# Re-timing the Pool engine's record scatters for the last groups of the step pipeline

A Trainium2 kernel in raw Bass, reviewed for correctness before it was run.

## The reference

~~~python
import numpy as np
import jax
import jax.numpy as jnp
def _softmax(x, axis=-1):
    return jax.nn.softmax(x, axis=axis)
def _gelu(x):
    return jax.nn.gelu(x, approximate=True)
def _silu(x):
    return jax.nn.silu(x)
def _sigmoid(x):
    return jax.nn.sigmoid(x)
def _layernorm(x, axis=-1, eps=1e-05):
    m = jnp.mean(x, axis=axis, keepdims=True)
    v = jnp.var(x, axis=axis, keepdims=True)
    return (x - m) / jnp.sqrt(v + eps)
def _scatter_add(tgt, idx, src, axis=0):
    return tgt.at[idx].add(src)
def _segment_sum(src, seg, n):
    return jax.ops.segment_sum(src, seg, n)
kernel_name = 'mk_flamingo_gated_d1_seqx_r8_84c938'
def setup_inputs(seed: int=0):
    np.random.seed(seed)
    _w = jnp.asarray
    def _rec_inputs():
        import jax
        import jax.numpy as jnp
        _rk = jax.random.key(seed)
        x = -0.0002928 + 1 * jax.random.normal(jax.random.fold_in(_rk, 1), (32, 128, 128), jnp.float32)
        _lenS = 128 - jax.random.randint(jax.random.fold_in(_rk, 7), (32,), 0, max(1, 128 // 4) + 1, jnp.int32)
        _lenS2 = 128 - jax.random.randint(jax.random.fold_in(_rk, 8), (32,), 0, max(1, 128 // 4) + 1, jnp.int32)
        _ctx_1024P = jax.random.normal(jax.random.fold_in(_rk, 11), (32, 16, 128), jnp.float32)
        _ctx_1024c = jax.random.dirichlet(jax.random.fold_in(_rk, 511), 0.3 * jnp.ones((16,), jnp.float32), (32, 128))
        _ctx_1024t = jnp.einsum('bsk,bkd->bsd', _ctx_1024c, _ctx_1024P)
        _ctx_1024t = _ctx_1024t * jax.lax.rsqrt(jnp.mean(jnp.square(_ctx_1024t)) + 1e-12) * 0.953939
        ctx_1024 = -1.39393e-06 + 0.999914 * (_ctx_1024t + 0.3 * jax.random.normal(jax.random.fold_in(_rk, 611), (32, 128, 128), jnp.float32))
        _g = jax.random.normal(jax.random.fold_in(_rk, 9001), (2, 1), jnp.float32)
        _g = jnp.sign(_g) * jnp.maximum(jnp.abs(_g), 1.0) + (_g == 0) * 1.0
        g_xattn = _g[0]
        g_ffn = _g[1]
        return (x, ctx_1024, g_xattn, g_ffn)
    x, ctx_1024, g_xattn, g_ffn = _rec_inputs()
    def _L0_xattn_setup():
        import jax, jax.numpy as jnp
        import numpy as np
        DIM = 128
        HEADS = 16
        HEAD_DIM = DIM // HEADS
        SCALE = HEAD_DIM ** (-0.5)
        B, N, S = (2, 256, 256)
        def _slice_head(x, W_qkv, b_qkv, idx):
            b, l, _ = x.shape
            qkv = (x @ W_qkv + b_qkv).reshape(b, l, 3, HEADS, HEAD_DIM)
            return jnp.transpose(qkv[:, :, idx], (0, 2, 1, 3))
        key = jax.random.key(seed)
        ks = jax.random.split(key, 5)
        return {'query': jax.random.normal(ks[0], (B, N, DIM), dtype=jnp.float32), 'key': jax.random.normal(ks[1], (B, S, DIM), dtype=jnp.float32), 'value': jax.random.normal(ks[2], (B, S, DIM), dtype=jnp.float32), 'W_qkv': jax.random.normal(ks[3], (DIM, 3 * DIM), dtype=jnp.float32) * DIM ** (-0.5), 'b_qkv': jnp.zeros((3 * DIM,), dtype=jnp.float32), 'W_out': jax.random.normal(ks[4], (DIM, DIM), dtype=jnp.float32) * DIM ** (-0.5), 'b_out': jnp.zeros((DIM,), dtype=jnp.float32)}
    _L0_xattn_all = _L0_xattn_setup()
    _L0_xattn_in = {k: v for k, v in _L0_xattn_all.items() if k in ('W_qkv', 'b_qkv', 'W_out', 'b_out')}
    del _L0_xattn_all
    def _L0_ffn_setup():
        import jax, jax.numpy as jnp
        import numpy as np
        def _moe_forward(x, Wg, W1, b1, W2, b2):
            B, S, H = x.shape
            E = Wg.shape[1]
            tokens = x.reshape(-1, H)
            T = tokens.shape[0]
            C = -(-T // E)
            logits = tokens @ Wg
            gates = jax.nn.softmax(logits, axis=-1)
            idx = jnp.argmax(gates, axis=1)
            mask1 = jax.nn.one_hot(idx, E, dtype=gates.dtype)
            locations1 = jnp.cumsum(mask1, axis=0) - 1.0
            mask1 = mask1 * (locations1 < C).astype(gates.dtype)
            loc_s = jnp.sum(locations1 * mask1, axis=1).astype(jnp.int32)
            gates1 = jnp.sum(gates * mask1, axis=1)
            loc_oh = jax.nn.one_hot(loc_s, C, dtype=gates.dtype)
            dispatch = mask1[:, :, None] * loc_oh[:, None, :]
            combine = gates1[:, None, None] * dispatch
            expert_in = jnp.einsum('tec,th->ech', dispatch, tokens)
            hidden = jax.nn.relu(jnp.einsum('ech,ehf->ecf', expert_in, W1) + b1[:, None, :])
            expert_out = jnp.einsum('ecf,efh->ech', hidden, W2) + b2[:, None, :]
            out = jnp.einsum('tec,ech->th', combine, expert_out)
            return out.reshape(B, S, H)
        key = jax.random.key(seed)
        ks = jax.random.split(key, 6)
        B, S, H, F, E = (4, 256, 128, 512, 8)
        x = jax.random.normal(ks[0], (B, S, H), dtype=jnp.float32)
        Wg = jax.random.normal(ks[1], (H, E), dtype=jnp.float32) * (1.0 / np.sqrt(H))
        W1 = jax.random.normal(ks[2], (E, H, F), dtype=jnp.float32) * (1.0 / np.sqrt(H))
        b1 = jnp.zeros((E, F), dtype=jnp.float32)
        W2 = jax.random.normal(ks[3], (E, F, H), dtype=jnp.float32) * (1.0 / np.sqrt(F))
        b2 = jnp.zeros((E, H), dtype=jnp.float32)
        return {'x': x, 'Wg': Wg, 'W1': W1, 'b1': b1, 'W2': W2, 'b2': b2}
    _L0_ffn_all = _L0_ffn_setup()
    _L0_ffn_in = {k: v for k, v in _L0_ffn_all.items() if k in ('Wg', 'W1', 'b1', 'W2', 'b2')}
    del _L0_ffn_all
    return {'x': x, 'ctx_1024': ctx_1024, 'g_xattn': g_xattn, 'g_ffn': g_ffn, 'L0_xattn_W_qkv': _L0_xattn_in['W_qkv'], 'L0_xattn_b_qkv': _L0_xattn_in['b_qkv'], 'L0_xattn_W_out': _L0_xattn_in['W_out'], 'L0_xattn_b_out': _L0_xattn_in['b_out'], 'L0_ffn_Wg': _L0_ffn_in['Wg'], 'L0_ffn_W1': _L0_ffn_in['W1'], 'L0_ffn_b1': _L0_ffn_in['b1'], 'L0_ffn_W2': _L0_ffn_in['W2'], 'L0_ffn_b2': _L0_ffn_in['b2']}
def reference(x, ctx_1024, g_xattn, g_ffn, L0_xattn_W_qkv, L0_xattn_b_qkv, L0_xattn_W_out, L0_xattn_b_out, L0_ffn_Wg, L0_ffn_W1, L0_ffn_b1, L0_ffn_W2, L0_ffn_b2):
    import jax
    import jax.numpy as jnp
    def _L0_xattn_ref(query, key, value, W_qkv, b_qkv, W_out, b_out):
        import jax, jax.numpy as jnp
        import numpy as np
        DIM = 128
        HEADS = 16
        HEAD_DIM = DIM // HEADS
        SCALE = HEAD_DIM ** (-0.5)
        B, N, S = (2, 256, 256)
        def _slice_head(x, W_qkv, b_qkv, idx):
            b, l, _ = x.shape
            qkv = (x @ W_qkv + b_qkv).reshape(b, l, 3, HEADS, HEAD_DIM)
            return jnp.transpose(qkv[:, :, idx], (0, 2, 1, 3))
        q = _slice_head(query, W_qkv, b_qkv, 0)
        k = _slice_head(key, W_qkv, b_qkv, 1)
        v = _slice_head(value, W_qkv, b_qkv, 2)
        attn = jnp.einsum('bhnd,bhsd->bhns', q, k) * SCALE
        attn = jax.nn.softmax(attn, axis=-1)
        out = jnp.einsum('bhns,bhsd->bhnd', attn, v)
        out = jnp.transpose(out, (0, 2, 1, 3)).reshape(query.shape[0], query.shape[1], DIM)
        return out @ W_out + b_out
    def _L0_ffn_ref(x, Wg, W1, b1, W2, b2):
        import jax, jax.numpy as jnp
        import numpy as np
        def _moe_forward(x, Wg, W1, b1, W2, b2):
            B, S, H = x.shape
            E = Wg.shape[1]
            tokens = x.reshape(-1, H)
            T = tokens.shape[0]
            C = -(-T // E)
            logits = tokens @ Wg
            gates = jax.nn.softmax(logits, axis=-1)
            idx = jnp.argmax(gates, axis=1)
            mask1 = jax.nn.one_hot(idx, E, dtype=gates.dtype)
            locations1 = jnp.cumsum(mask1, axis=0) - 1.0
            mask1 = mask1 * (locations1 < C).astype(gates.dtype)
            loc_s = jnp.sum(locations1 * mask1, axis=1).astype(jnp.int32)
            gates1 = jnp.sum(gates * mask1, axis=1)
            loc_oh = jax.nn.one_hot(loc_s, C, dtype=gates.dtype)
            dispatch = mask1[:, :, None] * loc_oh[:, None, :]
            combine = gates1[:, None, None] * dispatch
            expert_in = jnp.einsum('tec,th->ech', dispatch, tokens)
            hidden = jax.nn.relu(jnp.einsum('ech,ehf->ecf', expert_in, W1) + b1[:, None, :])
            expert_out = jnp.einsum('ecf,efh->ech', hidden, W2) + b2[:, None, :]
            out = jnp.einsum('tec,ech->th', combine, expert_out)
            return out.reshape(B, S, H)
        return _moe_forward(x, Wg, W1, b1, W2, b2)
    x = x + jnp.tanh(g_xattn[0]) * _L0_xattn_ref(_layernorm(x, axis=-1), ctx_1024, ctx_1024, L0_xattn_W_qkv, L0_xattn_b_qkv, L0_xattn_W_out, L0_xattn_b_out)
    x = x + jnp.tanh(g_ffn[0]) * _L0_ffn_ref(_layernorm(x, axis=-1), L0_ffn_Wg, L0_ffn_W1, L0_ffn_b1, L0_ffn_W2, L0_ffn_b2)
    return x
_drawn_inputs = setup_inputs
def setup_inputs(seed=0):
    import zlib
    import numpy as np
    out = dict(_drawn_inputs(seed))
    spreads = {'L0_xattn_b_qkv': (0.0, 0.1),
     'L0_xattn_b_out': (0.0, 0.1),
     'L0_ffn_b1': (0.0, 0.36),
     'L0_ffn_b2': (0.0, 0.1)}
    factors = {}
    for name, (base, spread) in spreads.items():
        noise = np.random.default_rng([zlib.crc32(name.encode()), seed]).standard_normal(out[name].shape)
        drawn = base * np.exp(spread * noise) if base else spread * noise
        out[name] = jnp.asarray(drawn.astype(out[name].dtype))
    for name, factor in factors.items():
        out[name] = (out[name] * factor).astype(out[name].dtype)
    return out
~~~

## The kernel before

This version passed the check below.

Parts that the change does not touch are left out, as marked.

~~~python
import struct
from contextlib import ExitStack
import concourse.bass as bass
from concourse import mybir
F32 = mybir.dt.float32
BF16 = mybir.dt.bfloat16
U32 = mybir.dt.uint32
ALU = mybir.AluOpType
ACT = mybir.ActivationFunctionType
AX = mybir.AxisListType
P = 128
GB = 4
EPS = 1e-5
Q_PARTS = (0, 0, 0, 1, 1, 2)
K_PARTS = (0, 1, 2, 0, 1, 0)
REC = 2 * P + 2
ONES_B = struct.unpack("<f", struct.pack("<I", 0x3F803F80))[0]
def flamingo_kernel(nc, x, ctx_in, g_xattn, g_ffn, w_qkv, b_qkv, w_out, b_out, wg, w1, b1, w2, b2, consts, out):
    B, L, D = x.shape
    E, _, F = w1.shape
    T = B * L
    CAP = -(-T // E)
    DE = D + E
    HEADS = 16
    HD = D // HEADS
    HV = 32
    SCALE = float(HD) ** -0.5
    NG = B // GB
    GT = GB * L
    SLOTS = len(Q_PARTS)
    HALF = P // 2
    HH = HEADS // 2
    KR = HALF - 2
    FC = F // P
    ET = CAP // P
    NONE = 2 * T
    FIRST, LAST = -8, 4 * (NG - 1) + 11
    assert L == P and D == P and CAP == 4 * P and F == 4 * P and E == 8
    with ExitStack() as ctx:
        def sb(name, shape, dt=F32):
            return ctx.enter_context(nc.sbuf_tensor(name, shape, dt))
        def ps(name, banks=2):
            return ctx.enter_context(nc.psum_tensor(name, [P, banks, 512], F32))
        def sem(name):
            return ctx.enter_context(nc.semaphore(name))
        def sem2(name):
            return [sem(name + "0"), sem(name + "1")]
        rec_dram = nc.dram_tensor("rec_dram", (T, REC), F32).ap()
        S = ps("S")
        TS = ps("TS")
        O = ps("O", 1)
        M = ps("M", 1)
        X = ps("X")
# ... lines 54 to 136 left out
        s_zero, s_vset, s_tanh, s_pset, s_gain = sem("s_zero"), sem("s_vset"), sem("s_tanh"), sem("s_pset"), sem("s_gain")
        x_in = [sem(f"x_in{i}") for i in range(NG)]
        c_in, m_in = sem2("c_in"), sem2("m_in")
        q_in, k_in = [sem(f"q_in{i}") for i in range(3)], [sem(f"k_in{i}") for i in range(3)]
# ... lines 141 to 153 left out
        a_xn = sem("a_xn")
        v_rl, v_on, v_x1, v_st2, v_mv2, g_xn2 = sem("v_rl"), sem("v_on"), sem("v_x1"), sem("v_st2"), sem("v_mv2"), sem("g_xn2")
        v_lraw, v_ldif, v_route, v_mask, v_pos, v_place, v_slot = (sem("v_lraw"), sem("v_ldif"), sem("v_route"), sem("v_mask"),
                                                                sem("v_pos"), sem("v_place"), sem("v_slot"))
# ... lines 158 to 170 left out
        rec_v = rec_dram.rearrange("(e t p) c -> e p t c", t=ET, p=P)
        def is_batch(n):
            return 0 <= n < B
        def is_group(g):
            return 0 <= g < NG
        BATCH_TASKS = ("m", "at", "back", "oT")
        def x_tasks(c):
# ... lines 178 to 185 left out
            bank2 = [("m", c - 1), ("back", c - 4), ("oT", c - 4)]
            ok = lambda t: t is not None and (is_batch(t[1]) if t[0] in BATCH_TASKS else is_group(t[1]))
            return [[t for t in bank if ok(t)] for bank in (bank0, bank1, bank2)]
        before = {}
# ... lines 190 to 195 left out
        emptied = {"v": v_v, "cT": a_cT, "k": a_kf, "xl": v_xl, "pos": v_pos, "xT": a_xT, "q": a_qf,
                   "m": v_m, "at": v_x1, "back": v_on, "oT": a_oT}
        m_out = M[0:HEADS, 0, 0:P]
        back_out = M[:, 0, 0:2 * L]
# ... lines 200 to 216 left out
        ZEROED = 8
# ... lines 218 to 224 left out
        def _(sp):
# ... lines 226 to 249 left out
            def pack(H, lo, hi):
# ... lines 251 to 259 left out
                for i in range(lo, hi):
                    side, s = pieces[i]
                    part = (K_PARTS if side == "k" else Q_PARTS)[s]
                    if i % SLOTS == 0:
                        sp.wait_ge(a_k if side == "k" else a_q, H + 1)
                    elif part == 1:
                        sp.wait_ge(k_rest if side == "k" else q_rest, H + 1)
                    elif part == 2:
                        sp.wait_ge(k_split if side == "k" else q_split, H + 1)
                    dst = (kp if side == "k" else qp)[H % 3][s:P:HD, :, :]
                    src = parts[side == "k"][H % 2][:, part, :]
                    sp.dma_start(dst, src).then_inc((k_in if side == "k" else q_in)[H % 3], 16)
            def step(c):
                j, g = c % GB, c // GB
                loads, stores = j == 0 and is_group(g + 2), j == 0 and is_group(g - 2)
                if is_batch(c - 1):
                    n, p = c - 1, (c - 1) % 2
                    G = n // GB
                    t0 = (n % GB) * L
                    for i in range(2):
                        sp.wait_ge((a_m, v_m)[i], c)
                        sp.dma_start(qp[G % 3][KR + i:P:HALF, :, t0:t0 + L], mrow[p][:, i, :]).then_inc(m_in[p], 16)
                if is_group(g + 1):
                    if g + 1 == 0:
                        if j == 2:
                            pack(0, 0, 2 * SLOTS)
                    elif j < 3:
                        pack(g + 1, 4 * j, 4 * j + 4)
                if stores:
                    sp.wait_ge(v_x1, GB * (g - 2) + GB)
                    sl = bass.ds((g - 2) * GB, GB)
                    sp.dma_start(out_v[:, sl, :], rec[(g - 2) % 3][:, :, D:2 * D]).then_inc(x1_out[(g - 2) % 3], 16)
# ... lines 292 to 295 left out
                if c == -8:
                    late_loads()
                if j == 1 and 2 <= g + 3 < NG:
                    rows = slice((g + 3) * GB, (g + 4) * GB)
                    sp.dma_start(x_sb[:, rows, 0:D], x_v[:, rows, :]).then_inc(x_in[g + 3], 16)
# ... lines 301 to 312 left out
            for p in range(3):
                sp.wait_ge(sent[p], zeros_sent(p) + 16 * GB * len(range(p, NG, 3)))
            for e in range(2):
                load_xe(e)
# ... lines 317 to 330 left out
            for p in range(3):
                sp.wait_ge(x1_out[p], 16 * len(range(p, NG, 3)))
            for p in range(2):
                sp.wait_ge(fin_out[p], 16 * ET * (E // 2))
        @block.tensor
        def _(pe):
            def group_task(name, idx):
                bank_free(pe, name, idx)
                if name == "cT":
# ... lines 340 to 344 left out
                    mm.then_inc(p_cT, 1)
                elif name == "xT":
                    pe.wait_ge(a_xn, idx + 1)
                    for k in range(GB):
                        mm = nc.tensor.transpose(X[:, 0, k * L:(k + 1) * L], xn[:, k, :], ident)
                    mm.then_inc(p_xT, 1)
                elif name == "k":
                    pe.wait_ge(a_cT, idx + 1)
                    if idx == 0:
                        pe.wait_ge(s_vset, 1)
                    nc.tensor.matmul(X[:, 1, :], wk_dh[:], cT[idx % 2][:], start=True, stop=True).then_inc(p_k, 1)
                elif name == "q":
                    pe.wait_ge(a_xT, idx + 1)
                    nc.tensor.matmul(X[:, 0, :], wq_dh[:], xnT[idx % 2][:], start=True, stop=True).then_inc(p_q, 1)
                elif name == "v":
                    for k in range(GB):
                        mm = nc.tensor.matmul(X[:, 1, k * L:(k + 1) * L], cT[idx % 2][:, k * L:(k + 1) * L],
                                              wqkv[:, 2 * D:3 * D], start=True, stop=True)
                    mm.then_inc(p_v, 1)
                elif name == "xl":
                    if idx == 0:
                        pe.wait_ge(v_wgc, 1)
# ... lines 367 to 369 left out
                    mm.then_inc(p_xl, 1)
                elif name == "pos":
                    pe.wait_ge(v_mask, idx + 1)
                    nc.tensor.matmul(X[:, 1, 0:GB * E], before_b[:], mask[:].rearrange("p k e -> p (k e)"), start=True, stop=False)
# ... lines 374 to 422 left out
            def step(c):
# ... lines 424 to 426 left out
                at_q = {0: [t for t in groups if t[0] in ("v", "cT") or t[0] == "k" and j == 3], 1: [],
                        2: [t for t in groups if t[0] in ("xT", "q", "xl") or t[0] == "k" and j == 2],
                        3: [t for t in groups if t[0] == "pos"]}
                if is_batch(c):
                    scores(c, 0)
                if is_batch(c - 2):
                    shifted(c - 2, 0)
                if is_batch(c - 1):
                    bank_free(pe, "m", c - 1)
                    pe.wait_ge(v_red, 4 * c)
                    nc.tensor.transpose(m_out, negm[(c - 1) % 2][:], ident).then_inc(p_m, 1)
                for t in at_q[0]:
                    group_task(t[0], t[1])
                if is_batch(c - 5):
                    bank_free(pe, "at", c - 5)
                    pe.wait_ge(a_oT, c - 4)
                    nc.tensor.matmul(X[:, 0, 0:DE], onT[(c - 5) % 2][:], wout_g[:], start=True, stop=True).then_inc(p_at, 1)
                if is_batch(c - 3):
                    values(c - 3, 0, 0)
                if is_batch(c - 4):
                    bank_free(pe, "back", c - 4)
                    pe.wait_ge(a_O, c - 3)
                    for u in range(2):
                        mm = nc.tensor.transpose(back_out[:, u * L:(u + 1) * L], oraw[(c - 4) % 2][:, u * L:(u + 1) * L], ident)
                    mm.then_inc(p_back, 1)
                if is_batch(c - 3):
                    values(c - 3, 0, 1)
                if is_batch(c):
                    scores(c, 1)
                if is_batch(c - 2):
                    shifted(c - 2, 1)
                for t in at_q[2]:
                    group_task(t[0], t[1])
                if is_batch(c - 3):
                    values(c - 3, 1, 0)
                for t in at_q[3]:
                    group_task(t[0], t[1])
                if is_batch(c - 4):
                    bank_free(pe, "oT", c - 4)
                    pe.wait_ge(v_on, c - 3)
                    nc.tensor.transpose(oT_out, on[(c - 4) % 2][:], ident).then_inc(p_oT, 1)
                if is_batch(c - 3):
                    values(c - 3, 1, 1)
                if c == -6:
# ... lines 471 to 523 left out
        def _(act):
# ... lines 525 to 551 left out
            def step(c):
                j, g = c % GB, c // GB
                if is_batch(c - 4):
                    n = c - 4
                    act.wait_ge(p_O, n + 1)
                    if n >= 2:
                        act.wait_ge(p_back, n - 1)
                    nc.scalar.activation(oraw[n % 2][:], o_out, ACT.Copy).then_inc(a_O, 1)
                if is_batch(c - 2):
                    exps(c - 2, 0, 0)
                if is_batch(c - 1):
                    n = c - 1
                    act.wait_ge(p_m, n + 1)
                    if n >= 2:
                        act.wait_ge(m_in[n % 2], 32 * (n // 2))
                    nc.scalar.activation(mrow[n % 2][:, 0, :], m_out, ACT.Copy).then_inc(a_m, 1)
                if is_batch(c - 2):
                    exps(c - 2, 0, 1)
                if j == (2 if g + 2 else 1) and is_group(g + 2):
                    H = g + 2
# ... lines 572 to 575 left out
                if c == -6:
                    act.wait_ge(s_bias, 64)
                if j == (3 if g + 2 else 2) and is_group(g + 2):
                    proj(1, g + 2)
                    if g + 2 == 0:
                        first_part(1, 0)
                if j == 2 and is_group(g + 2) and g + 2 != 0:
                    normed1(g + 2, (2, 3)).then_inc(a_xn, 1)
                if c == -5:
                    act.wait_ge(s_vset, 2)
                if c == -4:
                    act.wait_ge(s_gain, 32)
                    nc.scalar.activation(tg[:], gains[:], ACT.Tanh).then_inc(s_tanh, 1)
                if j == 1 and is_group(g + 2) and g + 2 >= 2:
                    normed1(g + 2, (0, 1))
                if is_batch(c - 2):
                    exps(c - 2, 1, 0)
                    exps(c - 2, 1, 1)
                if j == 2 and is_group(g + 2):
                    H = g + 2
# ... lines 596 to 598 left out
                    nc.scalar.activation(xnT[H % 2][:], X[:, 0, :], ACT.Copy).then_inc(a_xT, 1)
                if j == 3 and is_group(g + 2):
                    proj(0, g + 2)
                if j == 3 and is_group(g + 2) and g + 2 != 0:
                    first_part(1, g + 2)
                if j == 3 and is_group(g + 2):
                    first_part(0, g + 2)
                if is_batch(c - 4):
                    n = c - 4
                    act.wait_ge(p_oT, n + 1)
# ... lines 609 to 611 left out
                if j == 1 and g + 2 == 0:
                    normed1(0, (0, 1, 2, 3)).then_inc(a_xn, 1)
                elif c == -3:
                    normed1(1, (0, 1))
                if j == 1 and is_group(g - 2):
                    G = g - 2
# ... lines 618 to 641 left out
        def _(dve):
            V = nc.vector
# ... lines 644 to 670 left out
            def residual(n):
# ... lines 672 to 674 left out
                if n % GB == 0 and G >= 3:
                    dve.wait_ge(sent[G % 3], zeros_sent(G % 3) + 16 * GB * (G // 3))
                    dve.wait_ge(x1_out[G % 3], 16 * (G // 3))
                V.tensor_tensor(row1, X[:, 0, 0:DE], x_sb[:, n, :], ALU.add).then_inc(v_x1, 1)
                dve.wait_ge(v_x1, n + 1)
                V.bn_stats(st2[:, n % GB, :], row1[:, 0:D]).then_inc(v_st2, 1)
            def moments2(G):
# ... lines 682 to 723 left out
            ROUTE = 4
            def route(G):
                def done(i):
                    dve.wait_ge(v_route, ROUTE * G + i)
                lgs = rec[G % 3][:, :, 2 * D:2 * D + E]
                dve.wait_ge(v_x1, GB * G + GB)
                if G >= 1:
                    dve.wait_ge(v_slot, G)
# ... lines 732 to 746 left out
                V.tensor_tensor(ldif[:], ldif[:], rs2[:, 1, :].unsqueeze(2).broadcast_to([P, GB, E]), ALU.mult).then_inc(v_ldif, 1)
            PLACE = 2
            def positions(G):
                dve.wait_ge(p_pos, G + 1)
                V.tensor_tensor(at_e[:].rearrange("p k e -> p (k e)"), X[:, 1, 0:GB * E],
                                mask[:].rearrange("p k e -> p (k e)"), ALU.mult).then_inc(v_pos, 1)
            def place(G):
                def done(i):
                    dve.wait_ge(v_place, PLACE * G + i)
                dve.wait_ge(v_pos, G + 1)
                dve.wait_ge(a_lexp, G + 1)
                V.tensor_reduce(loc[:], at_e[:], AX.X, ALU.add)
                V.tensor_reduce(lsum[:], lexp[:], AX.X, ALU.add).then_inc(v_place, 1)
                V.tensor_copy(rec[G % 3][:, :, 2 * D + 1], token_code[:, bass.ds(G * GB, GB)])
                done(1)
                V.tensor_scalar(over[:], loc[:], float(CAP), float(NONE), ALU.is_ge, ALU.mult)
                V.scalar_tensor_tensor(base[:], choice[:], float(CAP), loc[:], ALU.mult, ALU.add).then_inc(v_place, 1)
                V.reciprocal(rec[G % 3][:, :, 2 * D], lsum[:])
                done(2)
                V.tensor_tensor(slot[G % 3][:], base[:], over[:], ALU.add).then_inc(v_slot, 1)
            def ones_in(i):
                V.memset(kp[i][:].rearrange("p h n -> p (h n)").bitcast(F32), ONES_B).then_inc(v_pad, 1)
            def weights():
                dve.wait_ge(s_wqkv, 16)
                V.tensor_copy(wk_dh[:].rearrange("p (a d h) -> p a d h", a=2, d=HD),
                              wqkv[:, D:2 * D].rearrange("p (a h d) -> p a d h", a=2, d=HD))
                V.tensor_copy(wq_dh[:].rearrange("p (a d h) -> p a d h", a=2, d=HD),
                              wqkv[:, 0:D].rearrange("p (a h d) -> p a d h", a=2, d=HD)).then_inc(s_vset, 1)
            def step(c):
                j, g = c % GB, c // GB
                if j == 2 and is_group(g - 2):
                    positions(g - 2)
                if is_batch(c):
                    top(c, 0)
                if is_batch(c - 1):
                    lower_part(c - 1)
                if j == 1 and is_group(g):
                    value_rows(g)
                if is_batch(c - 5):
                    residual(c - 5)
                if is_batch(c - 4):
                    normalise(c - 4)
                if j == 0 and is_group(g - 2):
                    moments2(g - 2)
                if c == -7:
                    gathered1(0)
                if c == -7:
                    weights()
                if j == 1 and is_group(g + 2) and g + 2 >= 2:
                    offset1(g + 2)
                if is_batch(c):
                    top(c, 1)
                if j == 0 and is_group(g):
                    x_logits(g)
                if j == 0 and is_group(g - 2):
                    route(g - 2)
                if j == 1 and is_group(g - 2):
                    scaled(g - 2)
                if j == 2 and is_group(g - 2):
                    place(g - 2)
                if c == -6:
                    split(dve, V, 1, 0)
                    moments1(1)
                if c == -5:
                    gathered1(1)
                    split(dve, V, 0, 0)
                    offset1(1)
                if c == -8:
                    moments1(0)
                if j == 3 and is_group(g + 3) and g + 3 >= 2:
                    moments1(g + 3)
                    gathered1(g + 3)
                if c == -7:
                    offset1(0)
                if c == -7:
                    dve.wait_ge(s_bias, 64)
                    V.tensor_scalar(bq_s[:], bqk[:, 0:1], SCALE, None, ALU.mult).then_inc(s_vset, 1)
                    ones_in(1)
            ones_in(0)
            dve.wait_ge(s_cst, 16)
            for c in range(FIRST, LAST + 1):
                if c == -4:
                    ones_in(2)
                    V.tensor_copy(before_b[:], cst[:, P:2 * P])
                    V.memset(ones_b[:], 1.0)
                    V.memset(mask[:], 0.0)
                    V.memset(seen[:], 0.0)
                    dve.wait_ge(p_wm, 1)
                    dve.wait_ge(s_wg, 16)
                    V.tensor_tensor(wg_c[:], wg_sb[:], O[:, 0, 0:E], ALU.subtract).then_inc(v_wgc, 1)
                    dve.wait_ge(s_late, 48)
                    dve.wait_ge(s_tanh, 1)
                    V.tensor_scalar(wout_g[:, 0:D], wout[:], tg[:, 0:1], None, ALU.mult)
                    V.tensor_scalar(bout_g[:, 0:D], bout[:], tg[:, 0:1], None, ALU.mult).then_inc(s_vset, 1)
                step(c)
                if c == 0:
                    dve.wait_ge(p_wT, 1)
                    V.tensor_copy(outT[:].rearrange("p i n -> p (i n)"), O[:, 0, 0:2 * P]).then_inc(v_wT, 1)
                if c == 1:
                    dve.wait_ge(p_wl, 1)
                    V.tensor_copy(wout_g[:, D:DE], O[:, 0, 0:E])
                    V.tensor_copy(bout_g[:, D:DE], O[:, 0, E:2 * E]).then_inc(v_wl, 1)
            def relus(e):
                p = e % 2
                for f in (1, 3):
                    dve.wait_ge(p_H, 4 * e + f + 1)
                    if e >= 2 and f == 1:
                        dve.wait_ge(p_Y, e - 1)
                    if f == 1 and e < E - 1:
                        if e >= 1:
                            dve.wait_ge(v_H, 2 * e)
                        load_b1(e + 1)
                    V.tensor_scalar(hid[p][:, f, :], (O if f == 1 else M)[:, 0, :], b1_dve[p][:, 0, f:f + 1], 0.0, ALU.add, ALU.max).then_inc(v_H, 1)
            def load_b1(e):
                return V.tensor_copy(b1_dve[e % 2][:], b1_all[:, bass.ds(e, 1), :])
            def finish(e):
                p = e % 2
                dve.wait_ge(xr_in[p], 16 * (e // 2) + 16)
                if e >= 2:
                    dve.wait_ge(fin_out[p], 64 * (e // 2))
                V.tensor_scalar(gate2[p][:], xr[p][:, :, D], tg[:, 1:2], None, ALU.mult).then_inc(v_gate2, 1)
                V.tensor_scalar(tok[p][:], xr[p][:, :, D + 1], -1.0, float(NONE), ALU.mult, ALU.add).then_inc(v_tok, 1)
                dve.wait_ge(p_Y, e + 1)
                if e >= 1:
                    dve.wait_ge(v_fin, e)
                V.tensor_tensor(yb[:].rearrange("p (t n) -> p t n", n=D), X[:, p, :].rearrange("p (t n) -> p t n", n=D),
                                b2_all[:, bass.ds(e, 1), :].broadcast_to([P, ET, D]), ALU.add).then_inc(v_yb, 1)
                dve.wait_ge(v_yb, e + 1)
                for t in range(ET):
                    mm = V.scalar_tensor_tensor(fin[p][:, t, :], yb[:, t * D:(t + 1) * D], gate2[p][:, t:t + 1],
                                                xr[p][:, t, 0:D], ALU.mult, ALU.add)
                mm.then_inc(v_fin, 1)
            dve.wait_ge(b12_in, 32)
            load_b1(0).then_inc(v_b1, 1)
            dve.wait_ge(v_b1, 1)
            relus(0)
            for e in range(1, E):
                relus(e)
                finish(e - 1)
            finish(E - 1)
        @block.gpsimd
        def _(pool):
            G_ = nc.gpsimd
            def fence():
                return G_.tensor_tensor(fence_p[:], pool_c[:, 0, 0:1], pool_c[:, 0, 0:1], ALU.add).then_inc(g_fence, 1)
            def root(H, mv, rs, ready, e):
                pool.wait_ge(ready, H + 1)
                G_.tensor_tensor(rs[:, 0, :], mv[:, :, 1], pool_c[:, 0, :], ALU.add).then_inc(e, 1)
                pool.wait_ge(e, H + 1)
                return G_.tensor_tensor(rs[:, 1, :], rs[:, 0, :], pool_c[:, 1, :], ALU.pow)
            def norm2(G):
                to, spread = rec[G % 3][:, :, 0:D], [P, GB, D]
                if G >= 1:
                    pool.wait_ge(v_ldif, G)
                root(G, mv2, rs2, v_mv2, g_e2).then_inc(g_rs2, 1)
                G_.tensor_tensor(to, rec[G % 3][:, :, D:2 * D], mv2[:, :, 0:1].broadcast_to(spread), ALU.subtract).then_inc(g_sub2, 1)
                pool.wait_ge(g_rs2, G + 1)
                pool.wait_ge(g_sub2, G + 1)
                G_.tensor_tensor(to, to, rs2[:, 1, :].unsqueeze(2).broadcast_to(spread), ALU.mult).then_inc(g_xn2, 1)
            def scatter(G, k):
                p = G % 3
                if k == 0:
                    if G == 0:
                        for q in range(3):
                            pool.wait_ge(sent[q], zeros_sent(q))
                    pool.wait_ge(g_xn2, G + 1)
                    pool.wait_ge(v_slot, G + 1)
                    if G == NG - 1:
                        pool.wait_ge(g_fence, NG - 1)
                    fence()
                G_.indirect_dma_start(rec_dram, bass.IndirectOffsetOnAxis(slot[p][:, k:k + 1], 0), rec[p][:, k, 0:REC], None,
                                      bounds_check=T - 1, oob_is_err=False).then_inc(sent[p], 16)
            def step(c):
                j, g = c % GB, c // GB
                if j == 0 and is_group(g + 2) and g + 2 >= 2:
                    root(g + 2, mv1, rs1, v_mv1, g_e1).then_inc(g_rs1, 1)
                if j == 0 and is_group(g - 2):
                    norm2(g - 2)
                if c in (-7, -3):
                    root(g + 2, mv1, rs1, v_mv1, g_e1).then_inc(g_rs1, 1)
                if c == -7:
                    for i in (1, 2):
                        G_.memset(qp[i][:].rearrange("p h n -> p (h n)").bitcast(F32), 0.0).then_inc(g_pad, 1)
                for i in ((c - 1,) if 0 <= c - 1 < ZEROED else ()):
                    zero_records(i)
                if j == 1 and is_group(g + 1) and g + 1 != 0:
                    split(pool, G_, 0, g + 1)
                if j == 2 and is_group(g):
                    H = g
                    pool.wait_ge(a_xn, H + 1)
                    pool.wait_ge(v_xl, H + 1)
                    if H == 0:
                        pool.wait_ge(v_wl, 1)
                    rows = x_sb[:, H * GB:(H + 1) * GB, :]
                    G_.tensor_tensor(rows, rows, bout_g[:].unsqueeze(1).broadcast_to([P, GB, DE]), ALU.add).then_inc(g_xb, 1)
                if j == 3 and is_group(g + 2) and g + 2 != 0:
                    split(pool, G_, 1, g + 2)
                if j == 3 and g - 2 == NG - 1:
                    for k in range(GB):
                        scatter(NG - 1, k)
                elif j == 3 and is_group(g - 2):
                    scatter(g - 2, 0)
                elif j < 3 and is_group(g - 3):
                    if is_batch(c - 5):
                        pool.wait_ge(v_x1, c - 4)
                    scatter(g - 3, j + 1)
            def zero_records(i):
                pool.dma_start(rec_dram[i * (T // ZEROED):(i + 1) * (T // ZEROED), :].rearrange("(p a) c -> p a c", p=P),
                               zeros[:].unsqueeze(1).broadcast_to([P, T // P // ZEROED, REC])).then_inc(sent[i % 3], 16)
            G_.memset(mean_w[:], 1.0 / D).then_inc(g_mean, 1)
            G_.memset(pool_c[:, 0, :], EPS)
            G_.memset(pool_c[:, 1, :], -0.5).then_inc(s_pset, 1)
            G_.memset(zeros[:], 0.0).then_inc(s_zero, 1)
            pool.wait_ge(s_zero, 1)
            for i in range(2):
                G_.memset(vals[i][:], 0.0).then_inc(g_zero, 1)
            pool.wait_ge(g_zero, 2)
            for i in range(2):
                for a in range(2):
                    one = a * (HV // 2) + HD
                    G_.memset(vals[i][:, :, a * HH:(a + 1) * HH, one:one + 1], 1.0).then_inc(g_vals, 1)
            pool.wait_ge(s_pset, 1)
            run_steps(step)
            def rows_out(e):
                p = e % 2
                pool.wait_ge(v_fin, e + 1)
                pool.wait_ge(v_tok, e + 1)
                pool.wait_ge(g_fence, NG + e)
                fence()
                for t in range(ET):
                    G_.indirect_dma_start(out_rows, bass.IndirectOffsetOnAxis(tok[p][:, t:t + 1], 0), fin[p][:, t, :], None,
                                          bounds_check=T - 1, oob_is_err=False).then_inc(fin_out[p], 16)
            for p in range(3):
                pool.wait_ge(x1_out[p], 16 * len(range(p, NG, 3)))
            for e in range(E):
                rows_out(e)
_INS = ['x', 'ctx_1024', 'g_xattn', 'g_ffn', 'L0_xattn_W_qkv', 'L0_xattn_b_qkv', 'L0_xattn_W_out', 'L0_xattn_b_out',
        'L0_ffn_Wg', 'L0_ffn_W1', 'L0_ffn_b1', 'L0_ffn_W2', 'L0_ffn_b2']
def kernel(**inputs):
    import numpy as _np
    import concourse.bacc as _bacc
    from concourse import mybir as _mybir
    from concourse.bass_utils import run_bass_kernel_spmd as _run
    nc = _bacc.Bacc("TRN2", target_bir_lowering=False, num_devices=1)
    arrays, args = {}, []
    for name in _INS:
        a = _np.ascontiguousarray(inputs[name])
        arrays[f"in_{name}_dram"] = a
        args.append(nc.dram_tensor(f"in_{name}_dram", a.shape, _mybir.dt.from_np(a.dtype), kind="ExternalInput").ap())
    n_b, n_e, n_k = inputs['x'].shape[0], inputs['L0_ffn_Wg'].shape[1], GB
    tokens = _np.arange(n_b * P, dtype=_np.float32).reshape(n_b, P).T
    consts = _np.concatenate([_np.eye(P), _np.triu(_np.ones((P, P)), 1),
                              _np.tile(_np.arange(n_e), (P, n_k)), 2 * n_b * P - tokens], axis=1).astype(_np.float32)
    arrays["in_consts_dram"] = consts
    args.append(nc.dram_tensor("in_consts_dram", consts.shape, _mybir.dt.float32, kind="ExternalInput").ap())
    shape = tuple(inputs['x'].shape)
    args.append(nc.dram_tensor("out_0_dram", shape, _mybir.dt.float32, kind="ExternalOutput").ap())
    flamingo_kernel(nc, *args)
    r = _run(nc, [arrays], core_ids=[0])
    return r.results[0]["out_0_dram"]
~~~

## The change

The record scatters on the Pool queue are normally spread one batch row per step over four steps, starting one step after a group's slots are computed. For the second-to-last group the change issues them earlier, two in the step where its slots become ready and two in the next. Its records then reach DRAM sooner, and the expert phase after the loop waits less. The pacing wait on `v_x1` loses its `is_batch` guard, because the remaining one-per-step scatters all fall where that batch exists.

~~~diff
--- before.py
+++ after.py
@@ -943,13 +943,15 @@
                     split(pool, G_, 1, g + 2)
                 if j == 3 and g - 2 == NG - 1:
                     for k in range(GB):
                         scatter(NG - 1, k)
+                elif j >= 2 and g - 2 == NG - 2:
+                    for k in range(GB // 2):
+                        scatter(NG - 2, (j - 2) * (GB // 2) + k)
                 elif j == 3 and is_group(g - 2):
                     scatter(g - 2, 0)
-                elif j < 3 and is_group(g - 3):
-                    if is_batch(c - 5):
-                        pool.wait_ge(v_x1, c - 4)
+                elif j < 3 and is_group(g - 3) and g - 3 < NG - 2:
+                    pool.wait_ge(v_x1, c - 4)
                     scatter(g - 3, j + 1)
             def zero_records(i):
                 pool.dma_start(rec_dram[i * (T // ZEROED):(i + 1) * (T // ZEROED), :].rearrange("(p a) c -> p a c", p=P),
                                zeros[:].unsqueeze(1).broadcast_to([P, T // P // ZEROED, REC])).then_inc(sent[i % 3], 16)
~~~

## The check

The check is the build for the chip, then a run in the instruction-level simulator with its race detector on. The run must end, and the outputs must be finite and agree with the reference within bounds. The ways it can end:

A. it passes
B. a data race: two accesses to the same memory (SBUF, PSUM or DRAM) that nothing orders, a PSUM bank conflict among them
C. a semaphore race: a wait that different increments can meet, or an increment or clear that is not ordered with a wait and can change what the wait sees
D. deadlock or hang: instructions wait on each other for ever, whether the build finds the cycle, the simulator stops, or the run times out
E. NaN or inf turns up in an output or on the way
F. wrong values: finite, but they differ from the reference by more than the check allows
G. a read of memory that was never written or still holds another tile's data, or an access out of bounds
H. the build refuses the kernel: no space, an operand or instruction that the hardware rules do not allow, or a check of the builder such as low-precision accumulation
I. the chip stops the program with an error

## The review, before the run

Constants: B=32, GB=4, NG=8, and steps run c=-8..39 with `j, g = c % GB, c // GB`. The edit only alters which `scatter(G, k)` runs in which Pool step. The main question is whether all 32 pairs are still issued, each once.

**Schedule before.** For G<7, k=0 ran at c=4G+11 and k=1..3 at c=4G+12..4G+14. Group 7 ran all four at c=39.

**Schedule after.**
- Groups 0 to 4: k=0 at 4G+11 (c=11..27), k=1..3 through c=4·4+14=30. At those steps g is at most 7, so `g - 2 == NG - 2` (g=8) is never true. Complete.
- Group 5, k=0: c=31, j=3, g=7. The new test needs g=8, so `scatter(5, 0)` runs.
- Group 5, k=1 and 2: c=32 and 33, g=8, j=0 and 1. `j >= 2` is false and `g - 3 < NG - 2` is 5<6, so both run.
- Group 5, k=3 is due at c=34, j=2, g=8. The chain first reaches `elif j >= 2 and g - 2 == NG - 2`, which is true. It issues `scatter(6, 0)` and `scatter(6, 1)`, and the later `elif j < 3 and is_group(g - 3) and g - 3 < NG - 2` is not evaluated. `scatter(5, 3)` has no other step.
- Group 6: k=0,1 at c=34 and k=2,3 at c=35. At c=36..38 `g - 3 < NG - 2` is 6<6, false, so there are no duplicates.
- Group 7: four at c=39, as before.

The total is 31 scatters instead of 32.

**Semaphore `sent[2]`.** It counts groups 2 and 5 plus the zeroing DMAs with index 2 and 5. SP waits after its steps: `sp.wait_ge(sent[p], zeros_sent(p) + 16 * GB * len(range(p, NG, 3)))`. For p=2 that is zeros_sent(2) + 128. The scatters give 64 from group 2 and 48 from group 5, so zeros_sent(2) + 112. Nothing else shown increments it. With two zeroing DMAs counted as 32, it reaches 144 against 160.

SP therefore never reaches `load_xe(e)`. With no expert input loaded, PE makes no `p_H`, DVE stops in `relus(0)`, and Pool stops in `rows_out(0)` on `v_fin`. No later Pool instruction supplies the missing 16.

**Earlier waits on `sent`.** `residual` waits for zeros_sent + `16 * GB * (G // 3)`. The largest for index 2 is G=5, needing zeros_sent + 64, which group 2 meets. For G=6 and 7 the indices are 0 and 1, and groups 0, 1, 3 and 4 are complete. The step loop should therefore finish, and the stop comes at SP's tail wait.

**Early group 6 scatters.** `scatter(6, 0)` waits `g_xn2 >= 7` and `v_slot >= 7`. `norm2(6)` ran on Pool at c=32, and `place(6)` is DVE step 34. The visible code gives `place(6)` no dependence on Pool work after c=34, so blocking there makes no cycle. Later k rely on the same waits in Pool's stream. DVE writes the gate and token columns before the instruction that raises `v_slot`.

**`fence_p`.** Fence 6 moves from c=35 to c=34 but still follows `norm2(6)` and its waits on later Pool instructions. Group 7 keeps `pool.wait_ge(g_fence, NG - 1)`; the k=0 calls of groups 0 to 6 still give 7. The omitted k=3 carries no fence.

**Dropped `is_batch` guard.** The branch now runs at c=12..33, so `c - 4` is 8..29, within the 32 increments of `v_x1`. Safe.

**Reuse of `rec[p]` and `slot[p]`.** Group 6 uses p=0 and group 5 uses p=2, so the earlier issue does not overlap buffers. The next writer of p=0 would be group 9, which does not exist.

**Shapes and numerics.** Operands, indices and dtypes are unchanged. Without the tail wait, 128 tokens' records would stay unscattered and give wrong values, but that wait stops the run first.

The place deserving least trust is the `elif` chain at c=34, where two groups need the same step.

Chances: A 2%, B 1%, C 1%, D 93%, E 0.5%, F 1.5%, G 0.5%, H 0.3%, I 0.2%.

Forecast: D

## The result

The version deadlocked.

~~~text
DeadlockException: Deadlock detected!
simulate(): machine quiescent with 24 timeline(s) still parked — deadlock:
  core 0 I-3180: parked on DeviceAcquire { device: Engine { engine: PE, component: WAIT_STAGE }, role: OTHER, parts: DeviceParts { mask: 65535, mode: 0 } }
  core 0 I-3180: parked on SemWait { wait: SyncWait { sync_type: semaphore, id: 208, ant_name: Some("xe_in0"), wait_mode: sem_ge_imm, wait_value: Some(16), wait_reg: None }, receive_overhead_ns: 29 }
  core 0 I-3181: parked on DeviceAcquire { device: Engine { engine: PE, component: WAIT_STAGE }, role: OTHER, parts: DeviceParts { mask: 65535, mode: 0 } }
  core 0 I-3182: parked on DeviceAcquire { device: Engine { engine: PE, component: WAIT_STAGE }, role: OTHER, parts: DeviceParts { mask: 65535, mode: 0 } }
  core 0 I-3183: parked on DeviceAcquire { device: Engine { engine: PE, component: WAIT_STAGE }, role: OTHER, parts: DeviceParts { mask: 65535, mode: 0 } }
  core 0 I-3185: parked on DeviceAcquire { device: Engine { engine: PE, component: WAIT_STAGE }, role: OTHER, parts: DeviceParts { mask: 65535, mode: 0 } }
  core 0 I-410: parked on SemWait { wait: SyncWait { sync_type: semaphore, id: 132, ant_name: Some("sent2"), wait_mode: sem_ge_imm, wait_value: Some(160), wait_reg: None }, receive_overhead_ns: 0 }
  core 0 I-4234: parked on SemWait { wait: SyncWait { sync_type: semaphore, id: 216, ant_name: Some("p_eT"), wait_mode: sem_ge_imm, wait_value: Some(1), wait_reg: None }, receive_overhead_ns: 8 }
  core 0 I-4236: parked on DeviceAcquire { device: Engine { engine: Activation, component: WAIT_STAGE }, role: OTHER, parts: DeviceParts { mask: 65535, mode: 0 } }
  core 0 I-4238: parked on DeviceAcquire { device: Engine { engine: Activation, component: WAIT_STAGE }, role: OTHER, parts: DeviceParts { mask: 65535, mode: 0 } }
  core 0 I-4239: parked on DeviceAcquire { device: Engine { engine: Activation, component: WAIT_STAGE }, role: OTHER, parts: DeviceParts { mask: 65535, mode: 0 } }
  core 0 I-4241: parked on DeviceAcquire { device: Engine { engine: Activation, component: WAIT_STAGE }, role: OTHER, parts: DeviceParts { mask: 65535, mode: 0 } }
  core 0 I-4243: parked on DeviceAcquire { device: Engine { engine: Activation, component: WAIT_STAGE }, role: OTHER, parts: DeviceParts { mask: 65535, mode: 0 } }
  core 0 I-4245: parked on DeviceAcquire { device: Engine { engine: Activation, component: WAIT_STAGE }, role: OTHER, parts: DeviceParts { mask: 65535, mode: 0 } }
[cut]
~~~

## The repair

A later version passed the same check. Against the failing version:

~~~diff
--- before.py
+++ after.py
@@ -935,29 +935,29 @@
                     H = g
                     pool.wait_ge(a_xn, H + 1)
                     pool.wait_ge(v_xl, H + 1)
                     if H == 0:
                         pool.wait_ge(v_wl, 1)
                     rows = x_sb[:, H * GB:(H + 1) * GB, :]
                     G_.tensor_tensor(rows, rows, bout_g[:].unsqueeze(1).broadcast_to([P, GB, DE]), ALU.add).then_inc(g_xb, 1)
                 if j == 3 and is_group(g + 2) and g + 2 != 0:
                     split(pool, G_, 1, g + 2)
-                if j == 3 and g - 2 == NG - 1:
+                if j < 3 and is_group(g - 3) and g - 3 < NG - 2:
+                    pool.wait_ge(v_x1, min(c - 4, B))
+                    scatter(g - 3, j + 1)
+                if j >= 2 and g - 2 == NG - 2:
+                    for k in range(GB // 2):
+                        scatter(NG - 2, (j - 2) * (GB // 2) + k)
+                elif j == 3 and g - 2 == NG - 1:
                     for k in range(GB):
                         scatter(NG - 1, k)
-                elif j >= 2 and g - 2 == NG - 2:
-                    for k in range(GB // 2):
-                        scatter(NG - 2, (j - 2) * (GB // 2) + k)
                 elif j == 3 and is_group(g - 2):
                     scatter(g - 2, 0)
-                elif j < 3 and is_group(g - 3) and g - 3 < NG - 2:
-                    pool.wait_ge(v_x1, c - 4)
-                    scatter(g - 3, j + 1)
             def zero_records(i):
                 pool.dma_start(rec_dram[i * (T // ZEROED):(i + 1) * (T // ZEROED), :].rearrange("(p a) c -> p a c", p=P),
                                zeros[:].unsqueeze(1).broadcast_to([P, T // P // ZEROED, REC])).then_inc(sent[i % 3], 16)
             G_.memset(mean_w[:], 1.0 / D).then_inc(g_mean, 1)
             G_.memset(pool_c[:, 0, :], EPS)
             G_.memset(pool_c[:, 1, :], -0.5).then_inc(s_pset, 1)
             G_.memset(zeros[:], 0.0).then_inc(s_zero, 1)
             pool.wait_ge(s_zero, 1)
             for i in range(2):
~~~

## Why

The fault is in the `elif` chain in Pool's `step(c)`, which holds both branches. The new branch `elif j >= 2 and g - 2 == NG - 2:` stands ahead of `elif j < 3 and is_group(g - 3) and g - 3 < NG - 2:`. One step satisfies both conditions, and only the first of them runs.

The numbers are B=32, GB=4, NG=8. At c=34, j=2 and g=8. The new test holds, since 8-2 equals 6, so Pool issues `scatter(6, 0)` and `scatter(6, 1)`. The later test would also hold, since 2 < 3 and 5 < 6, and would have issued `scatter(5, 3)`, but it is not evaluated.

No other step yields that call. Group 5 gets k=0 at c=31, k=1 at c=32 and k=2 at c=33. The step c=35 belongs to the new branch again, and from c=36 on g-3 is 6, which fails the last condition. So 31 scatters are issued instead of 32.

Each scatter adds 16 to `sent[p]` with p = G % 3. For p=2 the sources are the two zeroing DMAs i=2 and i=5 (32), group 2 (64) and group 5. Group 5 now gives 48, for a total of 144.

After its steps SP executes `sp.wait_ge(sent[p], zeros_sent(p) + 16 * GB * len(range(p, NG, 3)))`. For p=2 this needs 32 + 128 = 160. The message prints exactly this wait: `sent2`, `wait_value: Some(160)`. The value reached is not printed; 144 comes from the count.

In SP's order this wait stands before `load_xe(e)`. PE is parked on `xe_in0` at 16, and I-4234, listed beside the Activation engine's parked instructions, waits for `p_eT` at 1. Both fit SP never reaching the expert loads, although the body of `load_xe` is in lines left out. There is no ring of engines each holding what another needs. SP waits for an increment whose instruction was never emitted, and nothing later in Pool's program adds to `sent[2]`. The list is cut, so where DVE and Pool were parked is not printed.

The part of the repair that matters takes the one-per-step branch out of the chain and makes it an independent `if`:

- At c=34 Pool now issues `scatter(5, 3)` and then `scatter(6, 0)` and `scatter(6, 1)`.
- No call is doubled. For j < 3 the remaining chain can fire only at g=8, j=2, and there it handles group 6, not group 5.
- All 32 pairs run once and `sent[2]` reaches 160.

This is a cure: the missing records are sent, and SP's wait is shown unchanged.

Two other edits play no part. `min(c - 4, B)` never acts, because this branch ends at c=34, where c - 4 is 30. Swapping the NG-1 and NG-2 branches changes nothing, because g - 2 cannot equal both. Removing the `is_batch` guard in the failing version was harmless too: there the branch ran for c=12..33, where c - 5 is always a batch.

That this edit alone would pass, without the other two edits, was not run.

## On a chip

A chip would hang as well: the instruction that should add the last 16 to `sent[2]` is not in the program, so SP's wait for 160 cannot be met. This rests on the code and on the Trainium skill's "Debugging Trainium Hangs", which lists unsatisfiable semaphore waits among the causes of a hang; no chip run is shown.

## The review in hindsight

The forecast was right, for the right reason. The deciding step was listing every `scatter(G, k)` with its step number and reaching c=34, where "The chain first reaches `elif j >= 2 and g - 2 == NG - 2`, which is true" and "`scatter(5, 3)` has no other step."

The second decisive step was turning the lost call into a semaphore sum. The review computed 144 against 160, and the tool printed the wait with 160.

It also checked the earlier waits on `sent`, in `residual`, and found they need only zeros_sent + 64 for index 2. That placed the stop in SP's tail rather than in the step loop, which fits the printed waits on `sent2` and `xe_in0`. It separated the deadlock from wrong values by noting that the wait stops the run before the unscattered records could be used.

The stops it named for DVE and Pool, in `relus(0)` and `rows_out(0)`, lie beyond the cut of the message and are neither confirmed nor contradicted. No real flaw in the argument shows.

## What to carry to other kernels

When a special case is added to an `elif` chain that schedules work by step number, list every (group, index) pair with its step and check that each is issued exactly once. In a software pipeline the last piece of one group can fall in the same step as the first piece of the next, and an `elif` then drops one of them. Count the increments that remain against every later wait on that semaphore: a dropped DMA is also a missing 16, and the stop may appear far away, on another engine.
